# Adaptive-norm transformer block with causal grouped-query attention and mixture of experts

A Trainium2 kernel in raw Bass, and a series of changes to it. Each change is traced through the code, then its result is given.

The kernel runs four phases, each with a separate instruction stream per engine, and hands k, q, v, z and x1 from phase to phase through DRAM scratch. Most matrix products are split into high and low parts: the scalar engine writes the high part, and the vector or gpsimd engine subtracts it to get the low part. The attention phase steps through score tiles held in three `st` banks, forms `phi` and `plo` in rings of six, and accumulates in `zp` with a lag of `LAG` steps behind the scores. The mix phase transposes `z` block by block, multiplies it by the gated output weights made from `raw`, adds the residual, normalises again and computes router logits. Counting semaphores, many of them primed with the depth of their ring, order every engine and DMA against the others.

## The inputs

The reference program's inputs, by name, type and shape:

~~~text
L0_attn_normalized_resid_pre: float32 [1, 4096, 512]
L0_attn_W_Q: float32 [32, 512, 64]
L0_attn_W_K: float32 [8, 512, 64]
L0_attn_W_V: float32 [8, 512, 64]
L0_attn_W_O: float32 [8, 64, 512]
L0_ffn_router_w: float32 [512, 8]
L0_ffn_router_b: float32 [8]
L0_ffn_expert_w: float32 [8, 512, 512]
L0_ffn_expert_b: float32 [8, 512]
L0_ffn_out_w: float32 [512, 512]
L0_ffn_out_b: float32 [512]
L0_c: float32 [1, 512]
L0_wmod: float32 [512, 3072]
~~~

## The kernel

This version passes the check below. Parts that the changes do not touch are left out, as marked.

~~~python
import math
from contextlib import ExitStack
import concourse.bass as bass
from concourse import mybir
F32 = mybir.dt.float32
F32R = mybir.dt.float32r
BF16 = mybir.dt.bfloat16
I32 = mybir.dt.int32
U32 = mybir.dt.uint32
FP16 = mybir.dt.float16
ALU = mybir.AluOpType
ACT = mybir.ActivationFunctionType
AX = mybir.AxisListType
P = 128
S = 4096
D = 512
C = D // P
BLK = 512
NB = S // BLK
TPB = BLK // P
HEADS = 8
GROUP = 4
DH = 64
PAIRS = HEADS // 2
KT = S // P
E = 8
NTILE = -(-((2 * S - E) // P + E) // 4) * 4
EPS = 1e-5
VHI, VMID, VONE, VLO = 0, DH, 2 * DH, 2 * DH + 1
VW = 3 * DH + 2
NEG = -1e30
SCALE = 1.0 / math.sqrt(DH)
P_SHIFT = 4 * math.log(2.0) / SCALE
# ... lines 34 to 39 left out
def project_phase(nc, io, sh):
    with ExitStack() as ctx:
        def sb(name, shape, dt):
            return ctx.enter_context(nc.sbuf_tensor(name, shape, dt))
        def sem(name):
            return ctx.enter_context(nc.semaphore(name))
        RAW = 4
# ... lines 47 to 69 left out
        QR = 4
        qh = [sb(f"qh{i}", [P, BLK], F32R) for i in range(QR)]
        ql = [sb(f"ql{i}", [P, BLK], F32R) for i in range(QR)]
        VR = 2
        vt = [sb(f"vt{i}", [P, HEADS, VW], BF16) for i in range(VR)]
        vr = [sb(f"vr{i}", [P, HEADS, DH], F32) for i in range(VR)]
        tp = [ctx.enter_context(nc.psum_tensor(f"tp{i}", [P, 512], F32)) for i in range(2)]
        NACC = 6
        acc = [ctx.enter_context(nc.psum_tensor(f"acc{i}", [P, 512], F32)) for i in range(NACC)]
# ... lines 79 to 111 left out
        NQK = 2 * PAIRS
        NIT = NQK + TPB
        HALF = NIT // 2
        X1_AFTER = 5
        PIECES = ([("mod", 0), ("mod", 1), ("wk", 0)] + [("wq", c) for c in range(C)]
                  + [("wv", 0)] + [("mod", m) for m in range(2, 6)])
        AT = {p: n for n, p in enumerate(PIECES)}
# ... lines 119 to 123 left out
        def _(sp):
            sp.dma_start(craw[:, :], io.c).then_inc(c_in, 16)
            sp.dma_start(xb[0][:, :, :], io.x[0]).then_inc(x_in[0], 16)
            for n, (kind, i) in enumerate(PIECES):
                if n >= RAW:
                    sp.wait_ge(raw_free[n % RAW], n // RAW)
                src = {"mod": io.wmod, "wk": io.wk, "wv": io.wv, "wq": io.wq}[kind][i]
                sp.dma_start(raw[n % RAW][:, :, :], src).then_inc(raw_in[n % RAW], 16)
                if n == X1_AFTER:
                    sp.dma_start(xb[1][:, :, :], io.x[1]).then_inc(x_in[1], 16)
            def stores(b, s, ahead):
                if ahead:
                    sp.wait_ge(xhat_done, b + 1)
                    sp.dma_start(xb[s][:, :, :], io.x[b + 2]).then_inc(x_in[s], 16)
                for n in range(NQK):
                    dst = io.k_scr if n < PAIRS else io.q_scr
                    sp.wait_ge(acc_read, NACC + b * NIT + n + 1)
                    for part, t in enumerate((qh, ql)):
                        sp.dma_start(dst[part, n % PAIRS, :, bass.ds(b * BLK, BLK)],
                                     t[n % QR][:, :].bitcast(F32)).then_inc(qk_sent[n % QR], 16)
                for t in range(TPB):
                    sp.wait_ge(v_ready, b * TPB + t + 1)
                    sp.dma_start(io.v_scr[:, :, b * TPB + t, :], vt[t % VR][:, :, :])\
                      .then_inc(v_sent[t % VR], 16)
            with sp.Fori(0, NB // 2 - 1) as it:
                for s in range(2):
                    stores(2 * it + s, s, True)
            for s in range(2):
                stores(NB - 2 + s, s, False)
            for i in range(QR):
                sp.wait_ge(qk_sent[i], 32 + NB * (NQK // QR) * 32)
            for i in range(VR):
                sp.wait_ge(v_sent[i], 16 + NB * (TPB // VR) * 16)
        @block.gpsimd
        def _(pool):
            for m in (sh.identf, sh.identb, sh.mask_qk, sh.mask_kq):
                pool.memset(m[:, :], 0.0).then_inc(const_done, 1)
            pool.memset(sh.eps[:, :], EPS).then_inc(const_done, 1)
            for t in vt:
                pool.memset(t[:, :, :], 1.0).then_inc(const_done, 1)
            pool.wait_ge(const_done, 5 + VR)
            for m in (sh.identf, sh.identb):
                pool.affine_select(out=m[:, :], in_=m[:, :], compare_op=ALU.not_equal, fill=1.0,
                                   base=0, pattern=[[-1, P]], channel_multiplier=1)\
                    .then_inc(const_done, 1)
            pool.affine_select(out=sh.mask_qk[:, :], in_=sh.mask_qk[:, :], compare_op=ALU.is_ge,
                               fill=NEG, base=0, pattern=[[-1, P]], channel_multiplier=1)\
                .then_inc(const_done, 1)
            pool.affine_select(out=sh.mask_kq[:, :], in_=sh.mask_kq[:, :], compare_op=ALU.is_ge,
                               fill=NEG, base=0, pattern=[[1, P]], channel_multiplier=-1)\
                .then_inc(const_done, 1)
        CONST = 9 + VR
        @block.scalar
        def _(act):
# ... lines 178 to 197 left out
            def high_parts(b, lo, hi):
                for n in range(lo, hi):
# ... lines 200 to 205 left out
                    else:
# ... lines 207 to 209 left out
                        act.activation(vt[k][:, :, VHI:VHI + DH],
                                       acc[n % NACC][:, :].rearrange("p (h d) -> p h d", h=HEADS),
                                       ACT.Copy).then_inc(hi_out, 1)
                        act.wait_ge(acc_read, NACC + b * NIT + n + 1)
                        act.activation(vt[k][:, :, VMID:VMID + DH], vr[k][:, :, :], ACT.Copy)\
# ... lines 215 to 218 left out
            def weights_high(w, kind):
                k, n = slot(kind)
                act.wait_ge(raw_in[k], n)
                act.activation(w[:, :, :], raw[k][:, :, :], ACT.Copy).then_inc(w_hi, 1)
            weights_high(wkh, "wk")
            for c in range(C):
                act.wait_ge(w_sum, c + 1)
                act.activation(wqh[:, c, :], wsum[2 + c % 2][:, :], ACT.Copy).then_inc(w_hi, 1)
            weights_high(wvh, "wv")
            def step(b, s, ahead):
                if ahead:
                    std_dev(b + 1)
                high_parts(b, 0, HALF)
                if ahead:
                    modulate(b + 1, 1 - s)
                high_parts(b, HALF, NIT)
# ... lines 235 to 241 left out
        def _(dve):
# ... lines 243 to 298 left out
            layer_norm(0, 0, 16)
            def mod_sections(ms, bank0, cols):
                for i, m in enumerate(ms):
                    dve.wait_ge(mod_mm, m + 1)
                    dve.tensor_copy(mrow[i][:, :], acc[bank0 + i][:, :]).then_inc(mod_row, 1)
                for i, (col, dst, add) in enumerate(cols):
                    dve.wait_ge(col_mm, col + 1)
                    dve.tensor_scalar_add(dst[:, :], acc[bank0 + len(ms) + i][:, ::P], add)\
                       .then_inc(col_done, 1)
            mod_sections([0, 1], 0, [(0, sa, 0.0), (1, ca1, 1.0)])
            low_h(0, 0)
            def weights_low(w, wh, kind, high_parts_made):
                k, n = slot(kind)
                dve.wait_ge(raw_in[k], n)
                dve.wait_ge(w_hi, high_parts_made)
                dve.tensor_tensor(w[:, :, :], raw[k][:, :, :], wh[:, :, :].bitcast(F32),
                                  ALU.subtract).then_inc(raw_free[k], 1)
            weights_low(wkl, wkh, "wk", 1)
            for c in range(C):
                k, n = slot("wq", c)
                dve.wait_ge(raw_in[k], n)
                g = raw[k][:, :, :].rearrange("p a (b g d) -> p (a b) g d", g=GROUP, d=DH)
                def out(t):
                    return t[:, :].rearrange("p (n d) -> p n d", d=DH)
# ... lines 323 to 330 left out
                dve.wait_ge(w_sum, c + 1)
                dve.wait_ge(w_hi, 2 + c)
                dve.tensor_tensor(wql[:, c, :], wsum[2 + c % 2][:, :],
                                  wqh[:, c, :].bitcast(F32), ALU.subtract).then_inc(w_lo, 1)
            weights_low(wvl, wvh, "wv", C + 2)
            def step(b, s, ahead, x_count):
                if ahead:
                    layer_norm(b + 1, 1 - s, x_count)
                low_parts(b, 0, HALF)
                if ahead:
                    low_h(b + 1, 1 - s)
                low_parts(b, HALF, NIT)
            with dve.Fori(0, NB // 2 - 1) as it:
                step(2 * it, 0, True, it * 16 + 16)
                step(2 * it + 1, 1, True, it * 16 + 32)
            step(NB - 2, 0, True, NB // 2 * 16)
            step(NB - 1, 1, False, 0)
            mod_sections([2, 3, 4, 5], 0, [])
            dve.wait_ge(mod_row, 6)
            dve.tensor_copy(sh.sb[:, :], mrow[1][:, :]).then_inc(g_chain, 1)
            dve.tensor_scalar_add(sh.cb1[:, :], mrow[2][:, :], 1.0).then_inc(g_chain, 1)
            n = 2
            for i, dst in ((0, sh.ga), (3, sh.gb)):
                g = mrow[i]
                dve.wait_ge(mod_row, 3 + i)
                dve.tensor_scalar(gneg[:, :], g[:, :], -1.0, None, ALU.mult).then_inc(g_chain, 1)
                dve.tensor_scalar(gsgn[:, :], g[:, :], 0.0, 2.0, ALU.is_ge, ALU.mult)\
                   .then_inc(g_chain, 1)
                dve.wait_ge(g_chain, n + 2)
                dve.tensor_tensor(gabs[:, :], g[:, :], gneg[:, :], ALU.max).then_inc(g_chain, 1)
                dve.wait_ge(g_chain, n + 3)
                dve.tensor_scalar(gneg[:, :], gabs[:, :], 0.25, None, ALU.max)\
                   .then_inc(g_chain, 1)
                dve.wait_ge(g_chain, n + 4)
                dve.scalar_tensor_tensor(dst[:, :], gsgn[:, :], -1.0, gneg[:, :], ALU.add,
                                         ALU.mult).then_inc(g_chain, 1)
                n += 5
                dve.wait_ge(g_chain, n)
        @block.tensor
        def _(pe):
            def mod_section(m, bank):
                k, n = slot("mod", m)
                pe.wait_ge(raw_in[k], n)
                for c in range(C):
                    last = pe.matmul(acc[bank][:, :], cwide[:, c, :], raw[k][:, c, :],
                                     start=(c == 0), stop=(c == C - 1))
                last.then_inc(mod_mm, 1)
                pe.wait_ge(mod_mm, m + 1)
                pe.sem_inc(raw_free[k], 1)
            def column(row, bank, row_count):
                pe.wait_ge(mod_row, row_count)
                for c in range(C):
                    last = pe.transpose(acc[bank][:, c * P:(c + 1) * P],
                                        mrow[row][:, c * P:(c + 1) * P], sh.identf[:, :])
                last.then_inc(col_mm, 1)
            def transposes(b):
# ... lines 387 to 396 left out
            def products(b, s, lo, hi):
                pe.wait_ge(h_low, 2 + (b + 1) * C)
                for n in range(lo, hi):
                    pe.wait_ge(acc_read, b * NIT + n + 1)
                    if n == PAIRS:
                        pe.wait_ge(w_lo, C)
                    if n == NQK:
                        wait_weights("wv")
                    if n < NQK:
                        wh, wl = (wkh, wkl) if n < PAIRS else (wqh, wql)
                        j = n % PAIRS * P
                        last = three_terms(pe, acc[n % NACC][:, :],
                                           lambda c: wh[:, c, j:j + P], lambda c: wl[:, c, j:j + P],
                                           lambda c: hh[s][:, c, :], lambda c: hl[s][:, c, :])
                    else:
                        j = (n - NQK) * P
                        last = three_terms(pe, acc[n % NACC][:, :],
                                           lambda c: hh[s][:, c, j:j + P],
                                           lambda c: hl[s][:, c, j:j + P],
                                           lambda c: wvh[:, c, :], lambda c: wvl[:, c, :])
                    last.then_inc(acc_done, 1)
            def step(b, s, ahead):
                products(b, s, 0, HALF)
                if ahead:
                    transposes(b + 1)
                products(b, s, HALF, NIT)
# ... lines 423 to 427 left out
                column(m, 2 + m, m + 1)
            transposes(0)
            pe.wait_ge(col_done, 2)
            wait_weights("wk")
            with pe.Fori(0, NB // 2 - 1) as it:
                for s in range(2):
                    step(2 * it + s, s, True)
            for s in range(2):
                step(NB - 2 + s, s, s == 0)
            pe.wait_ge(acc_read, NACC + NB * NIT)
            for m in range(2, 6):
                mod_section(m, m - 2)
LAG = 3
CAP = (1, 2, 3, 2)
NEXT = 2
TAIL = 2
LEAD = 6
POOL_EVERY = 4
def attention_schedule():
    steps, first, last = [], [], []
    for head in range(2):
        for j in range(NB):
            first.append(len(steps))
            tiles = list(range(TPB * (j + 1)))
            if j > 0:
                full, short = tiles[:-TPB + 1], tiles[-TPB + 1:]
                tiles = full[:-1] + short[:-TAIL] + full[-1:] + short[-TAIL:]
# ... lines 455 to 459 left out
    units = len(first)
    todo = [(max(0, first[u] - LEAD), it) for u in range(NEXT, units) for it in items(u)]
    todo += [(len(steps) - 1, it) for u in range(units, units + NEXT) for it in items(u)]
    carried = [[] for _ in steps]
    for g in reversed(range(len(steps))):
        while todo and todo[-1][0] >= g and (len(carried[g]) < CAP[steps[g][4]] or g == 0):
            carried[g].insert(0, todo.pop()[1])
    return steps, first, last, [it for u in range(NEXT) for it in items(u)], carried
def attend_phase(nc, io, sh):
    STEPS, FIRST, LAST, AHEAD, CARRIED = attention_schedule()
    ORDER = AHEAD + [it for c in CARRIED for it in c]
    NG = len(STEPS)
    NU = len(FIRST)
    ST, SQ = 3, 3
    NI = -(-(len(ORDER) - len(AHEAD)) // SQ) * SQ
    LEFT = NI - (len(ORDER) - len(AHEAD))
    with ExitStack() as ctx:
        def sb(name, shape, dt):
            return ctx.enter_context(nc.sbuf_tensor(name, shape, dt))
        def sem(name):
            return ctx.enter_context(nc.semaphore(name))
# ... lines 481 to 483 left out
        PR = 6
# ... lines 485 to 493 left out
        st = [ctx.enter_context(nc.psum_tensor(f"st{i}", [P, BLK], F32)) for i in range(ST)]
        zp = ctx.enter_context(nc.psum_tensor("zp", [P, TPB, 256], F32))
        sq = [ctx.enter_context(nc.psum_tensor(f"sq{i}", [P, BLK], F32)) for i in range(SQ)]
# ... lines 497 to 515 left out
        LOADS = 7
        PARTS = ((0, slice(0, NEXT * BLK)), (0, slice(NEXT * BLK, S)), (1, slice(0, S)))
        ROW_FILLS = {NEXT: 1, NB: 2}
# ... lines 519 to 524 left out
        NPOOL = lows(NG - 1, True)
        NDVE = NG - NPOOL
        block = ctx.enter_context(nc.Block())
        @block.sync
        def _(sp):
            def load(pair, i, cols, landed):
                rows = slice(i * DH, (i + 1) * DH)
                tiles = slice(cols.start // P, cols.stop // P)
                for dst, lo, src, part in ((kk, 0, io.k_scr, 0), (kk, DH, io.k_scr, 1),
                                           (qq, 0, io.q_scr, 0), (qq, DH, io.q_scr, 0),
                                           (k1, 0, io.k_scr, 0), (q1, 0, io.q_scr, 1)):
                    sp.dma_start(dst[i][lo:lo + DH, cols].bitcast(F32),
                                 src[part, pair, rows, cols]).then_inc(landed, 16)
                sp.dma_start(v[i][:, tiles, :], io.v_scr[:, 2 * pair + i, tiles, :])\
                  .then_inc(landed, 16)
            def store(pair, u):
                i, j = divmod(u, NB)
                sp.wait_ge(z_ready, 2 + pair * NU + u + 1)
                sp.dma_start(io.z_scr[j, :, :, bass.ds((2 * pair + i) * DH, DH)],
                             zo[u % 2][:, :, :]).then_inc(z_sent[u % 2], 16)
            load(0, 0, PARTS[0][1], early_in)
            load(0, 0, PARTS[1][1], kqv_in[0])
            load(0, 1, PARTS[2][1], kqv_in[1])
            with sp.Fori(0, PAIRS - 1) as pair:
                for i in range(2):
                    for j in range(NB):
                        store(pair, i * NB + j)
                    load(pair + 1, i, slice(0, S), kqv_in[i])
            for u in range(NU):
                store(PAIRS - 1, u)
            for i in range(2):
                sp.wait_ge(z_sent[i], 16 + PAIRS * NU // 2 * 16)
        @block.gpsimd
        def _(pool):
# ... lines 559 to 570 left out
            with pool.Fori(0, PAIRS) as pair:
# ... lines 572 to 586 left out
                for g in range(NG):
                    if by_pool(g):
                        pool.wait_ge(exp_done, ST + pair * NG + g + 1)
                        pool.tensor_tensor(plo[g % PR][:, :], p32[g % PR][:, :],
                                           phi[g % PR][:, :], ALU.subtract)\
# ... lines 592 to 596 left out
        def _(act):
            act.sem_inc(exp_done, ST)
            act.sem_inc(z_copied, 2)
            act.preload_act_table(ACT.Exp)
            with act.Fori(0, PAIRS) as pair:
                def copy_z(u, half):
                    act.wait_ge(pv_done, PR + pair * NG + LAST[u] - (0 if half else TAIL) + 1)
                    if half == 0:
                        act.wait_ge(z_ready, pair * NU + u + 1)
                    q = slice(2 * half, 2 * half + 2)
                    act.activation(zs[u % 2][:, q, 0:VW - 1], zp[:, q, 0:VW - 1], ACT.Copy)\
                       .then_inc(z_copied, 1)
                for g in range(NG):
                    w = width(g)
                    scores = st[g % ST][:, 0:w] if w > P else st[g % ST][:, P:2 * P]
                    act.wait_ge(st_done, pair * NG + g + 1)
                    act.wait_ge(pv_done, pair * NG + g + 1)
                    act.activation(phi[g % PR][:, 0:w], scores, ACT.Exp, scale=SCALE)
                    act.activation(p32[g % PR][:, 0:w], scores, ACT.Exp, scale=SCALE)\
                       .then_inc(exp_done, 1)
                    for half in range(2):
                        back = LAG - TAIL * (1 - half)
                        if g - back in LAST:
                            copy_z(LAST.index(g - back), half)
                for half in range(LAG <= TAIL, 2):
                    copy_z(NU - 1, half)
        @block.vector
        def _(dve):
# ... lines 625 to 649 left out
            def low_p(pair, g):
                w = width(g)
                if not by_pool(g):
                    dve.wait_ge(exp_done, ST + pair * NG + g + 1)
                    dve.tensor_tensor(plo[g % PR][:, 0:w], p32[g % PR][:, 0:w],
                                      phi[g % PR][:, 0:w], ALU.subtract).then_inc(plo_dve, 1)
            def inverse_sums(pair, u):
                dve.wait_ge(z_copied, 2 + 2 * (pair * NU + u) + 2)
# ... lines 658 to 684 left out
        def _(pe):
            pe.sem_inc(pv_done, PR)
            def item(pair, n):
# ... lines 688 to 699 left out
                if it[0] == "max":
# ... lines 701 to 707 left out
                    if kb == j:
                        last = pe.matmul(sq[n % SQ][:, w - P:w], sh.identb[:, :],
                                         sh.mask_qk[:, :], start=False, stop=True)
                else:
                    pe.wait_ge(m4_done, pair * NU + u + 1)
                    for q in range(TPB):
# ... lines 714 to 716 left out
            def scores(g):
                u, head, j, kt, q0 = STEPS[g]
                q1st = min(q0, TPB - 2)
                at = (q0 - q1st) * P
                out = st[g % ST][:, 0:at + width(g)]
                keys = slice(kt * P, (kt + 1) * P)
                queries = slice(j * BLK + q1st * P, (j + 1) * BLK)
                pe.matmul(out, kk[head][:, keys], qq[head][:, queries], start=True, stop=False)
                last = pe.matmul(out, k1[head][:, keys], q1[head][:, queries],
                                 start=False, stop=kt < TPB * j)
                if kt >= TPB * j:
                    last = pe.matmul(st[g % ST][:, at:at + P], sh.identb[:, :],
                                     sh.mask_kq[:, :], start=False, stop=True)
                last.then_inc(st_done, 1)
            def p_v_waits(pair, g):
                if by_pool(g):
                    pe.wait_ge(plo_pool, pair * NPOOL + lows(g, True))
                else:
                    pe.wait_ge(plo_dve, pair * NDVE + lows(g, False))
            def p_v(pair, g):
                u, head, j, kt, q0 = STEPS[g]
                for q in range(q0, TPB):
                    c = (q - q0) * P
                    if g == FIRST[u] and q % 2 == 0:
                        pe.wait_ge(z_copied, 2 * (pair * NU + u) + q // 2 + 1)
                    pe.matmul(zp[:, q, 0:VW - 1], phi[g % PR][:, c:c + P],
                              v[head][:, kt, 0:VW - 1], start=(kt == 0 and q % 2 == 0),
                              stop=False, skip_group_check=True)
                    last = pe.matmul(zp[:, q, 0:VONE + 1], plo[g % PR][:, c:c + P],
                                     v[head][:, kt, 0:VONE + 1], start=False,
                                     stop=(g == LAST[u]), skip_group_check=True)
                last.then_inc(pv_done, 1)
            def iteration(pair, final):
                n = len(AHEAD)
                for g in range(NG):
                    u = STEPS[g][0]
                    if g == FIRST[u]:
                        pe.wait_ge(sq_read, SQ + pair * NI + ORDER.index(("row", u)) + 1)
                    if g >= LAG:
                        p_v_waits(pair, g - LAG)
                    else:
                        pe.wait_ge(exp_done, pair * NG + g + 1)
                    scores(g)
                    for m in range(n, n + len(CARRIED[g])):
                        if not (final and ORDER[m][1] >= NU):
                            item(pair, m)
                    n += len(CARRIED[g])
                    if g >= LAG:
                        p_v(pair, g - LAG)
                for g in range(NG - LAG, NG):
                    p_v_waits(pair, g)
                    p_v(pair, g)
                if LEFT and not final:
                    pe.sem_inc(sq_done, LEFT)
            for n in range(len(AHEAD)):
                item(0, n)
            pe.wait_ge(k1_fill, 1)
            pe.wait_ge(q1_first, 1)
            with pe.Fori(0, PAIRS - 1) as pair:
                iteration(pair, False)
            iteration(PAIRS - 1, True)
def mix_phase(nc, io, sh):
    with ExitStack() as ctx:
        def sb(name, shape, dt):
            return ctx.enter_context(nc.sbuf_tensor(name, shape, dt))
        def sem(name):
            return ctx.enter_context(nc.semaphore(name))
        def bank(name, shape=(P, 512)):
            return ctx.enter_context(nc.psum_tensor(name, list(shape), F32))
        raw = sb("mraw", [P, C, 512], F32)
        woh, wol = (sb(n, [P, C, D], F32R) for n in ("woh", "wol"))
        rw = sb("rw", [P, C, E], F32)
        rwh, rwl = (sb(n, [P, C, E], F32R) for n in ("rwh", "rwl"))
# ... lines 790 to 802 left out
        th = [bank(f"th{i}") for i in range(2)]
        acc = [bank(f"macc{i}") for i in range(2)]
        lgt = sb("lgt", [E, BLK], F32)
        lg = bank("lg")
        lt = bank("lt", (P, TPB, E))
        w_in = [sem(f"mw_in{i}") for i in range(3)]
        small_in = sem("small_in")
        z_in = sem("z_in")
        x_in = [sem(f"mx_in{i}") for i in range(2)]
        we_in = sem("we_in")
        w_scaled = sem("w_scaled")
        ow_scaled = sem("ow_scaled")
        ow_hi = sem("ow_hi")
        ow_lo = sem("ow_lo")
        w_hi = sem("mw_hi")
        w_lo = sem("mw_lo")
        obg_done = sem("obg_done")
        tz_done = sem("tz_done")
# ... lines 821 to 833 left out
        th_done = sem("th_done")
        h_high = sem("h_high2")
        h_low = sem("h_low2")
        h_sent = sem("h_sent")
        lg_done = sem("lg_done")
        lg_read = sem("lg_read")
        lt_done = sem("lt_done")
        lt_seen = sem("lt_seen")
        lt_read = sem("lt_read")
        block = ctx.enter_context(nc.Block())
        @block.sync
        def _(sp):
            sp.dma_start(raw[:, :, :], io.wo).then_inc(w_in[0], 16)
            sp.dma_start(z[:, :, :], io.z_scr[0]).then_inc(z_in, 16)
            sp.dma_start(xt[0][:, :, :], io.x[0]).then_inc(x_in[0], 16)
            sp.dma_start(rw[:, :, :], io.rw).then_inc(w_in[2], 16)
            sp.dma_start(rb[:, :], io.rb).then_inc(small_in, 16)
            sp.dma_start(ob[:, :], io.ob.broadcast_to([P, D])).then_inc(small_in, 16)
            sp.dma_start(xt[1][:, :, :], io.x[1]).then_inc(x_in[1], 16)
            sp.wait_ge(tz_done, C)
            sp.dma_start(z[:, :, :], io.z_scr[1]).then_inc(z_in, 16)
            sp.wait_ge(w_lo, 1)
            sp.dma_start(raw[:, :, :], io.ow).then_inc(w_in[1], 16)
            sp.wait_ge(tz_done, 2 * C)
            sp.dma_start(z[:, :, :], io.z_scr[2]).then_inc(z_in, 16)
            def step(b, s, e, more_x, more_z):
                sp.wait_ge(h_done, b + 1)
                sp.dma_start(io.h_scr[bass.ds(b * BLK, BLK), :].rearrange("(t p) d -> p t d", p=P),
                             h[:, :, :]).then_inc(h_sent, 16)
                sp.wait_ge(x1o_done, b + 1)
                sp.dma_start(io.x1_scr[b], xt[s][:, :, :]).then_inc(x1_sent, 16)
                if more_z:
                    sp.wait_ge(tz_done, (b + 3) * C)
                    sp.dma_start(z[:, :, :], io.z_scr[b + 3]).then_inc(z_in, 16)
                if more_x:
                    sp.wait_ge(x1_sent, (b + 1) * 16)
                    sp.dma_start(xt[s][:, :, :], io.x[b + 2]).then_inc(x_in[s], 16)
                if s == 0:
                    sp.dma_start(sh.weraw[:, e, :, :], io.we[e]).then_inc(we_in, 16)
            with sp.Fori(0, NB // 2 - 2) as it:
                for s in range(2):
                    step(2 * it + s, s, it, True, True)
            for b in range(NB - 4, NB):
                step(b, b % 2, b // 2, b + 2 < NB, b + 3 < NB)
            sp.wait_ge(we_in, NB // 2 * 16)
            sp.wait_ge(x1_sent, NB * 16)
            sp.wait_ge(h_sent, 16 + NB * 16)
        @block.gpsimd
        def _(pool):
            pool.wait_ge(small_in, 32)
            pool.tensor_tensor(ob[:, :], ob[:, :], sh.gb[:, :], ALU.mult).then_inc(obg_done, 1)
            pool.wait_ge(obg_done, 1)
            def residual(b, s):
                pool.wait_ge(xhat_done, (b + 1) * TPB)
                for t in range(TPB):
                    last = pool.tensor_tensor(xt[s][:, t, :], xt[s][:, t, :], ob[:, :], ALU.add)
                last.then_inc(x1o_done, 1)
            pool.wait_ge(w_in[1], 16)
            for c in range(C):
                last = pool.tensor_tensor(raw[:, c, :], raw[:, c, :], sh.gb[:, :], ALU.mult)
            last.then_inc(ow_scaled, 1)
            residual(0, 0)
            residual(1, 1)
            pool.wait_ge(ow_hi, 1)
            pool.tensor_tensor(sh.owl[:, :, :], raw[:, :, :], sh.owh[:, :, :].bitcast(F32),
                               ALU.subtract).then_inc(ow_lo, 1)
            with pool.Fori(1, NB // 2) as it:
                for s in range(2):
                    residual(2 * it + s, s)
        @block.scalar
        def _(act):
            act.sem_inc(h_sent, 16)
            act.sem_inc(lg_read, 1)
            act.sem_inc(lt_read, 1)
            for c in range(C):
                act.wait_ge(w_scaled, c + 1)
                act.activation(woh[:, c, :], raw[:, c, :], ACT.Copy).then_inc(w_hi, 1)
            def z_high_part(b, s, c):
                if c == 0 and not (isinstance(b, int) and b < 2):
                    act.wait_ge(acc_done, (b - 1) * TPB)
                act.wait_ge(tz_done, b * C + c + 1)
                act.activation(zh[s][:, c, :], tz[c % 2][:, :], ACT.Copy).then_inc(z_high, 1)
            def deviation(b):
                act.wait_ge(mv_done, b + 1)
                act.activation(sd[:, :], mv[:, :, 1], ACT.Sqrt, bias=sh.eps[:, 0:1])\
                   .then_inc(sd_done, 1)
            def h_high_part(b, c):
                if c == 0:
                    act.wait_ge(lg_done, b)
                act.wait_ge(th_done, b * C + c + 1)
                act.activation(hh[:, c, :], th[c % 2][:, :], ACT.Copy).then_inc(h_high, 1)
            def logits_by_token(b):
                act.wait_ge(lt_done, b + 1)
                act.activation(sh.logits[:, bass.ds(b * TPB, TPB), :], lt[:, :, :], ACT.Copy)\
                   .then_inc(lt_read, 1)
            def logits(b):
                act.wait_ge(lg_done, b + 1)
                act.activation(lgt[:, :], lg[0:E, :], ACT.Identity, bias=rb[:, 0:1])\
                   .then_inc(lg_read, 1)
            def step(b, s, z, h, r):
                if h:
                    deviation(b - 1)
                if z:
                    z_high_part(b + 1, 1 - s, 0)
                    z_high_part(b + 1, 1 - s, 1)
                if r:
                    logits(b - 2)
                if h:
                    h_high_part(b - 1, 0)
                if z:
                    z_high_part(b + 1, 1 - s, 2)
                if h:
                    h_high_part(b - 1, 1)
                if z:
                    z_high_part(b + 1, 1 - s, 3)
                if h:
                    h_high_part(b - 1, 2)
                    h_high_part(b - 1, 3)
                if r:
                    logits_by_token(b - 2)
            for c in range(C):
                z_high_part(0, 0, c)
            act.wait_ge(w_in[2], 16)
            act.activation(rwh[:, :, :], rw[:, :, :], ACT.Copy).then_inc(w_hi, 1)
            act.wait_ge(small_in, 32)
            step(0, 0, True, False, False)
            step(1, 1, True, True, False)
            act.wait_ge(ow_scaled, 1)
            act.activation(sh.owh[:, :, :], raw[:, :, :], ACT.Copy).then_inc(ow_hi, 1)
            act.preload_act_table(ACT.Sqrt)
            with act.Fori(1, NB // 2 - 1) as it:
                for s in range(2):
                    step(2 * it + s, s, True, True, True)
            for s in range(2):
                step(NB - 2 + s, s, s == 0, True, True)
# ... lines 969 to 972 left out
        def _(dve):
            dve.sem_inc(z_low, 2)
            dve.sem_inc(x1_done, 2)
            dve.sem_inc(h_low, 2)
            def z_low_part(b, s, c):
                dve.wait_ge(z_high, b * C + c + 1)
                dve.tensor_tensor(zl[s][:, c, :], tz[c % 2][:, :], zh[s][:, c, :].bitcast(F32),
                                  ALU.subtract).then_inc(z_low, 1)
            def residual(b, s, t):
                dve.wait_ge(acc_done, b * TPB + t + 1)
                dve.tensor_tensor(xt[s][:, t, :], acc[t % 2][:, :], xt[s][:, t, :], ALU.add)\
                   .then_inc(x1_done, 1)
                dve.wait_ge(x1_done, 2 + b * TPB + t + 1)
                dve.bn_stats(bst[:, t, :], xt[s][:, t, :]).then_inc(bn_done, 1)
            def layer_norm(b, s):
# ... lines 988 to 993 left out
                for t in range(TPB):
                    dve.scalar_tensor_tensor(xhat[:, t, :], xt[s][:, t, :], mv[:, t, 0:1],
                                             sh.cb1[:, :], ALU.subtract, ALU.mult)\
                       .then_inc(xhat_done, 1)
                dve.wait_ge(sd_done, b + 1)
                dve.reciprocal(rstd[:, :], sd[:, :]).then_inc(rstd_done, 1)
                dve.wait_ge(rstd_done, b + 1)
                dve.wait_ge(xhat_done, b * TPB + TPB)
                if not isinstance(b, int) or b > 0:
                    dve.wait_ge(th_done, b * C)
                dve.wait_ge(h_sent, b * 16 + 16)
# ... lines 1005 to 1008 left out
            def h_low_part(b, c):
                dve.wait_ge(h_high, b * C + c + 1)
                dve.tensor_tensor(hl[:, c, :], th[c % 2][:, :], hh[:, c, :].bitcast(F32),
                                  ALU.subtract).then_inc(h_low, 1)
            def step(b, s, z, o, h, x_count):
                if h:
                    layer_norm(b - 1, 1 - s)
                if o:
                    dve.wait_ge(x_in[s], x_count)
                for t in range(TPB):
                    if z:
                        z_low_part(b + 1, 1 - s, t)
                    if o:
                        residual(b, s, t)
                    if h and t > 0:
                        h_low_part(b - 1, t - 1)
                if h:
                    h_low_part(b - 1, C - 1)
            dve.wait_ge(w_in[0], 16)
            for c in range(C):
                dve.tensor_tensor(raw[:, c, :], raw[:, c, :], sh.ga[:, :], ALU.mult)\
                   .then_inc(w_scaled, 1)
            dve.wait_ge(w_hi, C)
            dve.tensor_tensor(wol[:, :, :], raw[:, :, :], woh[:, :, :].bitcast(F32),
                              ALU.subtract).then_inc(w_lo, 1)
            for c in range(C):
                z_low_part(0, 0, c)
            dve.wait_ge(w_hi, C + 1)
            dve.tensor_tensor(rwl[:, :, :], rw[:, :, :], rwh[:, :, :].bitcast(F32),
                              ALU.subtract).then_inc(w_lo, 1)
            step(0, 0, True, True, False, 16)
            step(1, 1, True, True, True, 16)
            with dve.Fori(1, NB // 2 - 1) as it:
                for s in range(2):
                    step(2 * it + s, s, True, True, True, it * 16 + 16)
            for s in range(2):
                step(NB - 2 + s, s, s == 0, True, True, NB // 2 * 16)
            step(NB, 0, False, False, True, 0)
        @block.tensor
        def _(pe):
            def z_turn(b, c):
                if c == 0:
                    pe.wait_ge(z_in, b * 16 + 16)
                pe.wait_ge(z_low, b * C + c + 1)
                for t in range(TPB):
                    last = pe.transpose(tz[c % 2][:, t * P:(t + 1) * P],
                                        z[:, t, c * P:(c + 1) * P], sh.identf[:, :])
                last.then_inc(tz_done, 1)
# ... lines 1057 to 1064 left out
            def attention_out(b, s, t):
# ... lines 1066 to 1068 left out
                tok = slice(t * P, (t + 1) * P)
                three_terms(pe, acc[t % 2][:, :], lambda c: zh[s][:, c, tok],
                            lambda c: zl[s][:, c, tok], lambda c: woh[:, c, :],
                            lambda c: wol[:, c, :]).then_inc(acc_done, 1)
            def logits_turn(b):
                pe.wait_ge(lg_read, b + 2)
# ... lines 1075 to 1085 left out
            def step(b, s, z, o, h, r):
                for t in range(TPB):
                    if z:
                        z_turn(b + 1, t)
                    if o:
                        attention_out(b, s, t)
                    if r and t == 0:
                        router(b - 2)
                    if h and t > 0:
                        h_turn(b - 1, t - 1)
                if r:
                    logits_turn(b - 2)
                if h:
                    h_turn(b - 1, C - 1)
            for c in range(C):
                z_turn(0, c)
            pe.wait_ge(w_lo, 1)
            step(0, 0, True, True, False, False)
            pe.wait_ge(w_lo, 2)
            step(1, 1, True, True, True, False)
            with pe.Fori(1, NB // 2 - 1) as it:
                for s in range(2):
                    step(2 * it + s, s, True, True, True, True)
            for s in range(2):
                step(NB - 2 + s, s, s == 0, True, True, True)
            step(NB, 0, False, False, True, True)
            router(NB - 1)
            logits_turn(NB - 1)
def experts_phase(nc, io, sh):
    N2 = 2 * KT
    with ExitStack() as ctx:
        def sb(name, shape, dt=F32):
            return ctx.enter_context(nc.sbuf_tensor(name, shape, dt))
        def sem(name):
            return ctx.enter_context(nc.semaphore(name))
# ... lines 1121 to 1132 left out
        PAD = KT // 2
        EPAD = E // 2
# ... lines 1135 to 1142 left out
        HOT = 4
# ... lines 1144 to 1157 left out
        tps = [ctx.enter_context(nc.psum_tensor(f"tps{i}", [P, C, P], F32)) for i in range(2)]
        acc = [ctx.enter_context(nc.psum_tensor(f"eacc{i}", [P, 512], F32)) for i in range(R4)]
# ... lines 1160 to 1188 left out
        SEL_LINK = 17
# ... lines 1190 to 1197 left out
        def _(sp):
            for e in range(NB // 2, E):
                sp.dma_start(sh.weraw[:, e, :, :], io.we[e]).then_inc(we_in, 16)
            sp.dma_start(eb[:, :, :], io.eb.unsqueeze(0).broadcast_to([P, E, D]))\
              .then_inc(eb_in, 16)
            def y_store(n, it, k, ahead):
                sp.wait_ge(gelu_done, n + 1)
                sp.dma_start(io.y_scr[bass.ds(n * P, P), :], gl[k][:, :]).then_inc(y_sent[k], 16)
            loop(sp, NTILE, y_store)
            for k in range(R4):
                sp.wait_ge(y_sent[k], 16 + NTILE // R4 * 16)
                sp.dma_start(gl[k][:, :], io.x1_scr[k // TPB, :, k % TPB, :])\
                  .then_inc(x1_in[k], 16)
            def result(n, b, t):
                sp.wait_ge(acc_read, R4 + NTILE + n + 1)
                sp.dma_start(io.out[b, :, t, :], gl[t][:, :]).then_inc(out_sent[t], 16)
            def next_x1(b, t):
                sp.wait_ge(out_sent[t], (b + 1) * 16)
                sp.dma_start(gl[t][:, :], io.x1_scr[b + 1, :, t, :]).then_inc(x1_in[t], 16)
            with sp.Fori(0, NB - 1) as b:
                result(b * TPB, b, 0)
                for t in range(1, TPB):
                    result(b * TPB + t, b, t)
                    next_x1(b, t - 1)
                next_x1(b, TPB - 1)
            for t in range(TPB):
                result((NB - 1) * TPB + t, NB - 1, t)
            for t in range(TPB):
                sp.wait_ge(out_sent[t], NB * 16)
# ... lines 1227 to 1306 left out
        def _(dve):
# ... lines 1308 to 1416 left out
            dve.wait_ge(ids_mm, R4 + N2 // HOT)
            dve.tensor_copy(ids[:, :], acc[3][:, 0:NTILE]).then_inc(ids_done, 1)
            def part(n, k):
                dve.wait_ge(high, n + 1)
                dve.tensor_tensor(hl[k % 2][:, :, :], tps[k % 2][:, :, :],
                                  hh[k % 2][:, :, :].bitcast(F32), ALU.subtract).then_inc(low, 1)
            def expert_step(n, it, k, ahead):
                if ahead:
# ... lines 1425 to 1517 left out
def adaln_block(nc, arrays, out):
    io, sh = Holder(), Holder()
    def scratch(name, shape, dt=F32):
        return nc.dram_tensor(name, shape, dt, kind="Internal").ap()
# ... lines 1522 to 1542 left out
    with ExitStack() as ctx:
        def sb(name, shape, dt):
            return ctx.enter_context(nc.sbuf_tensor(name, shape, dt))
# ... lines 1546 to 1555 left out
        with nc.sbuf_tensor("weraw", [P, E, C, D], F32) as sh.weraw:
            mix_phase(nc, io, sh)
        experts_phase(nc, io, sh)
def kernel(**inputs):
# ... lines 1560 to 1580 left out
    aps = {n: nc.dram_tensor(f"in_{n}", a.shape, mybir.dt.from_np(a.dtype),
                             kind="ExternalInput").ap() for n, a in laid.items()}
    out = nc.dram_tensor("out", [S, D], F32, kind="ExternalOutput").ap()
# ... lines 1584 to 1587 left out
~~~

## The check

Each version is built for the chip and then run in the instruction-level simulator with its race detector on. The run must end, and the outputs must be finite and agree with the reference within bounds. A version can fail by a data race (a PSUM bank conflict among them), a semaphore race, a deadlock, NaN or inf, wrong values, a read of memory that it has not written, or a refusal by the build. The simulator fills memory that was never written with NaN and refuses most reads of bytes that still belong to an earlier tile.

## Change 1, to the kernel above

~~~diff
--- before.py
+++ after.py
@@ -918,7 +918,7 @@
                 act.activation(sd[:, :], mv[:, :, 1], ACT.Sqrt, bias=sh.eps[:, 0:1])\
                    .then_inc(sd_done, 1)
             def h_high_part(b, c):
-                if c == 0:
+                if c == 0 and not (isinstance(b, int) and b == 0):
                     act.wait_ge(lg_done, b)
                 act.wait_ge(th_done, b * C + c + 1)
                 act.activation(hh[:, c, :], th[c % 2][:, :], ACT.Copy).then_inc(h_high, 1)
@@ -953,6 +953,9 @@
                     logits_by_token(b - 2)
             for c in range(C):
                 z_high_part(0, 0, c)
+            for c in range(C):
+                act.wait_ge(w_scaled, c + 1)
+                act.activation(woh[:, c, :], raw[:, c, :], ACT.Copy).then_inc(w_hi, 1)
             act.wait_ge(w_in[2], 16)
             act.activation(rwh[:, :, :], rw[:, :, :], ACT.Copy).then_inc(w_hi, 1)
             act.wait_ge(small_in, 32)
~~~

The change adds a second loop in the scalar engine's stream that copies `raw` into `woh` after the first z high parts, and skips the `lg_done` wait in `h_high_part` for block 0. Two things are to be checked: whether `dve.wait_ge(w_hi, C + 1)` guarantees that `rwh` is written, and whether every read of `raw` and write of `woh` is ordered against their other users.

The scalar stream now increments `w_hi` nine times: C = 4 in the first loop, 4 in the added loop, then once at the `rwh` copy. The vector stream still executes `dve.wait_ge(w_hi, C + 1)`, a threshold of 5. The fifth increment comes from the added copy with c = 0, and three more copies and `act.wait_ge(w_in[2], 16)` stand before `rwh` is written. The subtraction into `rwl` is released after one added copy and reads `rwh`, which nothing in this phase has written yet.

The added loop follows `z_high_part(0, 0, 3)`, so `tz_done` is at least 4. That count also passes `sp.wait_ge(tz_done, C)`, and `w_lo` is already 1. The load of `io.ow` is thus unordered against the added reads of `raw`, and the tensor engine's reads of `woh` against the added writes. Both come later: that load queues behind the load of `io.z_scr[1]`, and `attention_out` follows `z_turn(1, 0)`, which needs that `z`. The skipped `lg_done` wait had threshold 0.

Verdict: it reads memory that it has not written, or goes out of bounds.

Result: the version read memory that it had not written, or went out of bounds.

~~~text
RuntimeError: Attempt to read data for sbuf tensor rwh (id: 117) accessed memory that's potentially conflicting with
  - q1_0 (line 478, 
~~~

## Change 2, to the kernel above

~~~diff
--- before.py
+++ after.py
@@ -345,14 +345,9 @@
                 step(2 * it + 1, 1, True, it * 16 + 32)
             step(NB - 2, 0, True, NB // 2 * 16)
             step(NB - 1, 1, False, 0)
-            mod_sections([2, 3, 4, 5], 0, [])
-            dve.wait_ge(mod_row, 6)
-            dve.tensor_copy(sh.sb[:, :], mrow[1][:, :]).then_inc(g_chain, 1)
-            dve.tensor_scalar_add(sh.cb1[:, :], mrow[2][:, :], 1.0).then_inc(g_chain, 1)
-            n = 2
-            for i, dst in ((0, sh.ga), (3, sh.gb)):
-                g = mrow[i]
-                dve.wait_ge(mod_row, 3 + i)
+            def residual_gate(section, dst, n):
+                g = acc[section - 2]
+                dve.wait_ge(mod_mm, section + 1)
                 dve.tensor_scalar(gneg[:, :], g[:, :], -1.0, None, ALU.mult).then_inc(g_chain, 1)
                 dve.tensor_scalar(gsgn[:, :], g[:, :], 0.0, 2.0, ALU.is_ge, ALU.mult)\
                    .then_inc(g_chain, 1)
@@ -364,8 +359,13 @@
                 dve.wait_ge(g_chain, n + 4)
                 dve.scalar_tensor_tensor(dst[:, :], gsgn[:, :], -1.0, gneg[:, :], ALU.add,
                                          ALU.mult).then_inc(g_chain, 1)
-                n += 5
-                dve.wait_ge(g_chain, n)
+                dve.wait_ge(g_chain, n + 5)
+            residual_gate(2, sh.ga, 0)
+            dve.wait_ge(mod_mm, 4)
+            dve.tensor_copy(sh.sb[:, :], acc[1][:, :])
+            dve.wait_ge(mod_mm, 5)
+            dve.tensor_scalar_add(sh.cb1[:, :], acc[2][:, :], 1.0)
+            residual_gate(5, sh.gb, 5)
         @block.tensor
         def _(pe):
             def mod_section(m, bank):
@@ -437,9 +437,9 @@
             pe.wait_ge(acc_read, NACC + NB * NIT)
             for m in range(2, 6):
                 mod_section(m, m - 2)
-LAG = 3
+LAG = 4
 CAP = (1, 2, 3, 2)
-NEXT = 2
+NEXT = 3
 TAIL = 2
 LEAD = 6
 POOL_EVERY = 4
@@ -752,16 +752,14 @@
                     u = STEPS[g][0]
                     if g == FIRST[u]:
                         pe.wait_ge(sq_read, SQ + pair * NI + ORDER.index(("row", u)) + 1)
-                    if g >= LAG:
-                        p_v_waits(pair, g - LAG)
-                    else:
-                        pe.wait_ge(exp_done, pair * NG + g + 1)
+                    pe.wait_ge(exp_done, pair * NG + g + 1)
                     scores(g)
                     for m in range(n, n + len(CARRIED[g])):
                         if not (final and ORDER[m][1] >= NU):
                             item(pair, m)
                     n += len(CARRIED[g])
                     if g >= LAG:
+                        p_v_waits(pair, g - LAG)
                         p_v(pair, g - LAG)
                 for g in range(NG - LAG, NG):
                     p_v_waits(pair, g)
@@ -905,9 +903,6 @@
             act.sem_inc(h_sent, 16)
             act.sem_inc(lg_read, 1)
             act.sem_inc(lt_read, 1)
-            for c in range(C):
-                act.wait_ge(w_scaled, c + 1)
-                act.activation(woh[:, c, :], raw[:, c, :], ACT.Copy).then_inc(w_hi, 1)
             def z_high_part(b, s, c):
                 if c == 0 and not (isinstance(b, int) and b < 2):
                     act.wait_ge(acc_done, (b - 1) * TPB)
@@ -918,7 +913,7 @@
                 act.activation(sd[:, :], mv[:, :, 1], ACT.Sqrt, bias=sh.eps[:, 0:1])\
                    .then_inc(sd_done, 1)
             def h_high_part(b, c):
-                if c == 0:
+                if c == 0 and not (isinstance(b, int) and b == 0):
                     act.wait_ge(lg_done, b)
                 act.wait_ge(th_done, b * C + c + 1)
                 act.activation(hh[:, c, :], th[c % 2][:, :], ACT.Copy).then_inc(h_high, 1)
@@ -953,6 +948,9 @@
                     logits_by_token(b - 2)
             for c in range(C):
                 z_high_part(0, 0, c)
+            for c in range(C):
+                act.wait_ge(w_scaled, c + 1)
+                act.activation(woh[:, c, :], raw[:, c, :], ACT.Copy).then_inc(w_hi, 1)
             act.wait_ge(w_in[2], 16)
             act.activation(rwh[:, :, :], rw[:, :, :], ACT.Copy).then_inc(w_hi, 1)
             act.wait_ge(small_in, 32)
@@ -1024,15 +1022,16 @@
                         h_low_part(b - 1, t - 1)
                 if h:
                     h_low_part(b - 1, C - 1)
+            for c in range(C):
+                z_low_part(0, 0, c)
             dve.wait_ge(w_in[0], 16)
             for c in range(C):
                 dve.tensor_tensor(raw[:, c, :], raw[:, c, :], sh.ga[:, :], ALU.mult)\
                    .then_inc(w_scaled, 1)
-            dve.wait_ge(w_hi, C)
-            dve.tensor_tensor(wol[:, :, :], raw[:, :, :], woh[:, :, :].bitcast(F32),
-                              ALU.subtract).then_inc(w_lo, 1)
             for c in range(C):
-                z_low_part(0, 0, c)
+                dve.wait_ge(w_hi, c + 1)
+                dve.tensor_tensor(wol[:, c, :], raw[:, c, :], woh[:, c, :].bitcast(F32),
+                                  ALU.subtract).then_inc(w_lo, 1)
             dve.wait_ge(w_hi, C + 1)
             dve.tensor_tensor(rwl[:, :, :], rw[:, :, :], rwh[:, :, :].bitcast(F32),
                               ALU.subtract).then_inc(w_lo, 1)
@@ -1099,9 +1098,9 @@
                     h_turn(b - 1, C - 1)
             for c in range(C):
                 z_turn(0, c)
-            pe.wait_ge(w_lo, 1)
+            pe.wait_ge(w_lo, C)
             step(0, 0, True, True, False, False)
-            pe.wait_ge(w_lo, 2)
+            pe.wait_ge(w_lo, C + 1)
             step(1, 1, True, True, True, False)
             with pe.Fori(1, NB // 2 - 1) as it:
                 for s in range(2):
~~~

The change computes the gates directly from `acc`, sets `LAG` to 4 and `NEXT` to 3, moves `p_v_waits` after `scores`, and splits `wol` into `C` pieces after the first z parts. Two things are to be checked: whether `exp_done` alone protects the `st` bank that `scores(g)` overwrites, and whether the load of `io.ow` into `raw` waits for every piece's read of `raw`.

`act.sem_inc(exp_done, ST)` primes the semaphore with 3, and each step adds one on the second of its two exponentials. `pe.wait_ge(exp_done, pair * NG + g + 1)` therefore needs the pair's steps through g - 3. Step g - 3 is the last reader of `st[g % ST]`, and the scalar queue is strict FIFO (the Trainium skill, "PSUM — Partial Sum Buffer"), so its first exponential precedes the counted one. The bank is protected, and `p_v_waits` still stands before `p_v`.

The vector stream now makes `wol` in four subtractions, each reading `raw[:, c, :]` and each incrementing `w_lo`. The tensor engine's thresholds become `C` and `C + 1`, but SP keeps `sp.wait_ge(w_lo, 1)` before `sp.dma_start(raw[:, :, :], io.ow)`. Its preceding `tz_done` wait concerns only the z parts, which now run earlier.

When c = 0 completes, `w_lo` is 1 and SP starts a load over all four pieces. The subtraction for c = 1 still has to wait for `w_hi` 2 and then read `raw[:, 1, :]`. No line orders the load after that read, nor after those for c = 2 and 3, so the load's write races with them.

Verdict: it fails with a data race.

Result: the version failed with a data race.

~~~text
RaceCondition: Single-core race (core 0)
WRITE(mraw) without proper synchronization with prior op READ(mraw) which is DVE instruction #2532, but this WRITE is only synchronized with DVE instructions through #2531. The current op is SDMA packets on HWDGE queue of SP (qSPDynamicHW) engines 0,1,2,3,4,5,6,7,8,9,10,11,12,13,14,15 (#316 on engine 0).
Prior Instruction I-18886 : DVE TensorTensor wait:S[mw_hi]>=2 out=[dt.float32r@wol_set+512:[[2048, 128], [1, 512]]] in=[dt.float32@mraw_set+512:[[2048, 128], [1, 512]], dt.float32@woh_set+512:[[2048, 128], [1, 512]]] op=AluOpType.subtract  update:S[mw_lo]++1
[cut]
~~~

## Change 3, to the kernel above

This one passes the check and is taken as given; later changes start from it.

~~~diff
--- before.py
+++ after.py
@@ -437,9 +437,9 @@
             pe.wait_ge(acc_read, NACC + NB * NIT)
             for m in range(2, 6):
                 mod_section(m, m - 2)
-LAG = 3
+LAG = 4
 CAP = (1, 2, 3, 2)
-NEXT = 2
+NEXT = 3
 TAIL = 2
 LEAD = 6
 POOL_EVERY = 4
@@ -752,16 +752,14 @@
                     u = STEPS[g][0]
                     if g == FIRST[u]:
                         pe.wait_ge(sq_read, SQ + pair * NI + ORDER.index(("row", u)) + 1)
-                    if g >= LAG:
-                        p_v_waits(pair, g - LAG)
-                    else:
-                        pe.wait_ge(exp_done, pair * NG + g + 1)
+                    pe.wait_ge(exp_done, pair * NG + g + 1)
                     scores(g)
                     for m in range(n, n + len(CARRIED[g])):
                         if not (final and ORDER[m][1] >= NU):
                             item(pair, m)
                     n += len(CARRIED[g])
                     if g >= LAG:
+                        p_v_waits(pair, g - LAG)
                         p_v(pair, g - LAG)
                 for g in range(NG - LAG, NG):
                     p_v_waits(pair, g)
@@ -843,8 +841,8 @@
         block = ctx.enter_context(nc.Block())
         @block.sync
         def _(sp):
+            sp.dma_start(z[:, :, :], io.z_scr[0]).then_inc(z_in, 16)
             sp.dma_start(raw[:, :, :], io.wo).then_inc(w_in[0], 16)
-            sp.dma_start(z[:, :, :], io.z_scr[0]).then_inc(z_in, 16)
             sp.dma_start(xt[0][:, :, :], io.x[0]).then_inc(x_in[0], 16)
             sp.dma_start(rw[:, :, :], io.rw).then_inc(w_in[2], 16)
             sp.dma_start(rb[:, :], io.rb).then_inc(small_in, 16)
@@ -852,7 +850,7 @@
             sp.dma_start(xt[1][:, :, :], io.x[1]).then_inc(x_in[1], 16)
             sp.wait_ge(tz_done, C)
             sp.dma_start(z[:, :, :], io.z_scr[1]).then_inc(z_in, 16)
-            sp.wait_ge(w_lo, 1)
+            sp.wait_ge(w_lo, C)
             sp.dma_start(raw[:, :, :], io.ow).then_inc(w_in[1], 16)
             sp.wait_ge(tz_done, 2 * C)
             sp.dma_start(z[:, :, :], io.z_scr[2]).then_inc(z_in, 16)
@@ -905,9 +903,6 @@
             act.sem_inc(h_sent, 16)
             act.sem_inc(lg_read, 1)
             act.sem_inc(lt_read, 1)
-            for c in range(C):
-                act.wait_ge(w_scaled, c + 1)
-                act.activation(woh[:, c, :], raw[:, c, :], ACT.Copy).then_inc(w_hi, 1)
             def z_high_part(b, s, c):
                 if c == 0 and not (isinstance(b, int) and b < 2):
                     act.wait_ge(acc_done, (b - 1) * TPB)
@@ -918,7 +913,7 @@
                 act.activation(sd[:, :], mv[:, :, 1], ACT.Sqrt, bias=sh.eps[:, 0:1])\
                    .then_inc(sd_done, 1)
             def h_high_part(b, c):
-                if c == 0:
+                if c == 0 and not (isinstance(b, int) and b == 0):
                     act.wait_ge(lg_done, b)
                 act.wait_ge(th_done, b * C + c + 1)
                 act.activation(hh[:, c, :], th[c % 2][:, :], ACT.Copy).then_inc(h_high, 1)
@@ -953,6 +948,9 @@
                     logits_by_token(b - 2)
             for c in range(C):
                 z_high_part(0, 0, c)
+            for c in range(C):
+                act.wait_ge(w_scaled, c + 1)
+                act.activation(woh[:, c, :], raw[:, c, :], ACT.Copy).then_inc(w_hi, 1)
             act.wait_ge(w_in[2], 16)
             act.activation(rwh[:, :, :], rw[:, :, :], ACT.Copy).then_inc(w_hi, 1)
             act.wait_ge(small_in, 32)
@@ -1024,15 +1022,16 @@
                         h_low_part(b - 1, t - 1)
                 if h:
                     h_low_part(b - 1, C - 1)
+            for c in range(C):
+                z_low_part(0, 0, c)
             dve.wait_ge(w_in[0], 16)
             for c in range(C):
                 dve.tensor_tensor(raw[:, c, :], raw[:, c, :], sh.ga[:, :], ALU.mult)\
                    .then_inc(w_scaled, 1)
-            dve.wait_ge(w_hi, C)
-            dve.tensor_tensor(wol[:, :, :], raw[:, :, :], woh[:, :, :].bitcast(F32),
-                              ALU.subtract).then_inc(w_lo, 1)
             for c in range(C):
-                z_low_part(0, 0, c)
+                dve.wait_ge(w_hi, c + 1)
+                dve.tensor_tensor(wol[:, c, :], raw[:, c, :], woh[:, c, :].bitcast(F32),
+                                  ALU.subtract).then_inc(w_lo, 1)
             dve.wait_ge(w_hi, C + 1)
             dve.tensor_tensor(rwl[:, :, :], rw[:, :, :], rwh[:, :, :].bitcast(F32),
                               ALU.subtract).then_inc(w_lo, 1)
@@ -1099,9 +1098,9 @@
                     h_turn(b - 1, C - 1)
             for c in range(C):
                 z_turn(0, c)
-            pe.wait_ge(w_lo, 1)
+            pe.wait_ge(w_lo, C)
             step(0, 0, True, True, False, False)
-            pe.wait_ge(w_lo, 2)
+            pe.wait_ge(w_lo, C + 1)
             step(1, 1, True, True, True, False)
             with pe.Fori(1, NB // 2 - 1) as it:
                 for s in range(2):
~~~

## Change 4, on top of change 3

~~~diff
--- before.py
+++ after.py
@@ -345,14 +345,9 @@
                 step(2 * it + 1, 1, True, it * 16 + 32)
             step(NB - 2, 0, True, NB // 2 * 16)
             step(NB - 1, 1, False, 0)
-            mod_sections([2, 3, 4, 5], 0, [])
-            dve.wait_ge(mod_row, 6)
-            dve.tensor_copy(sh.sb[:, :], mrow[1][:, :]).then_inc(g_chain, 1)
-            dve.tensor_scalar_add(sh.cb1[:, :], mrow[2][:, :], 1.0).then_inc(g_chain, 1)
-            n = 2
-            for i, dst in ((0, sh.ga), (3, sh.gb)):
-                g = mrow[i]
-                dve.wait_ge(mod_row, 3 + i)
+            def residual_gate(section, dst, n):
+                g = acc[section - 2]
+                dve.wait_ge(mod_mm, section + 1)
                 dve.tensor_scalar(gneg[:, :], g[:, :], -1.0, None, ALU.mult).then_inc(g_chain, 1)
                 dve.tensor_scalar(gsgn[:, :], g[:, :], 0.0, 2.0, ALU.is_ge, ALU.mult)\
                    .then_inc(g_chain, 1)
@@ -364,8 +359,13 @@
                 dve.wait_ge(g_chain, n + 4)
                 dve.scalar_tensor_tensor(dst[:, :], gsgn[:, :], -1.0, gneg[:, :], ALU.add,
                                          ALU.mult).then_inc(g_chain, 1)
-                n += 5
-                dve.wait_ge(g_chain, n)
+                dve.wait_ge(g_chain, n + 5)
+            residual_gate(2, sh.ga, 0)
+            dve.wait_ge(mod_mm, 4)
+            dve.tensor_copy(sh.sb[:, :], acc[1][:, :])
+            dve.wait_ge(mod_mm, 5)
+            dve.tensor_scalar_add(sh.cb1[:, :], acc[2][:, :], 1.0)
+            residual_gate(5, sh.gb, 5)
         @block.tensor
         def _(pe):
             def mod_section(m, bank):
~~~

The change drops the copies of the last four modulation sections into `mrow` and computes `sh.ga`, `sh.sb`, `sh.cb1` and `sh.gb` directly from the `acc` banks. Two things are to be checked: whether each `mod_mm` and `g_chain` threshold in `residual_gate` covers the result read next, and whether the writes of `sh.sb` and `sh.cb1`, which increment no semaphore, finish before their readers in `mix_phase` start.

`mod_section(m, m - 2)` puts sections 2 to 5 into `acc[0]` to `acc[3]`, and each adds one to `mod_mm` after sections 0 and 1. The waits for 3, 4, 5 and 6 thus each cover the bank read next, and no later product of this phase reuses it. In `residual_gate` the first two operations raise `g_chain` to n + 2, then `gabs`, the new `gneg` and `dst` raise it to n + 3, n + 4 and n + 5. Every dependent operation waits for its producer's count. With n = 0 and then 5, the ten increments match. Each instruction takes at most one input from PSUM, because `tp` and `acc` fill the eight PSUM banks and `gneg`, `gsgn` and `gabs` are therefore in SBUF.

`sh.sb` and `sh.cb1` are written on the vector engine between the two gates. Five more vector instructions follow, and the stream ends with a wait for `g_chain` 10. The Trainium skill, "VectorE: DVE Perf Modes", states that a semaphore or one intervening vector instruction removes the stale read; here five instructions and a wait for the last of them stand between. The printed reader of `sh.cb1`, `layer_norm` in `mix_phase`, is on the same engine, with the whole attention stream before it, and no printed line on another engine reads `sh.sb` or `sh.cb1`.

Verdict: it passes the check.

Result: the version passed the check.
